# Audio tower layer: convolution, batch norm, attention, then top-16 multi-head attention

A Trainium2 kernel in raw Bass, and a series of changes to it. Each change is traced through the code, then its result is given.

The kernel first convolves all batches into `hT` and derives the batch-norm scale and bias. It then runs numbered periods `j`, in which 48 steps per batch (8 heads by 6 query tiles) pass through a pipeline of scores, top-16 search, penalty, masked transposed scores, exponential and head product, each at a fixed lag. In the same periods the "front" of the next batch (layer norms, single-head attention, positional convolution, q/k/v) and the "end" of the current one run, with their tensor-engine work as jobs in slots "F" and "G": the tensor engine fills a PSUM bank and the scalar engine copies it out one period later. Jobs are counted by `s_full` and `s_drain`, steps by semaphores such as `s_sc`, `s_wT`, `s_pv` and `s_o`. Inside the loop the two slots use the two banks of `pair[3]`, and the head product `obank` takes the last 128 columns of the "G" bank.

## The inputs

The reference program's inputs, by name, type and shape:

~~~text
x: float32 [8, 750, 128]
L0_tok_W: float32 [128, 640]
L0_tok_b: float32 [128]
L0_tok_gamma: float32 [128]
L0_tok_beta: float32 [128]
L0_attn_Wq: float32 [128, 128]
L0_attn_bq: float32 [128]
L0_attn_Wk: float32 [128, 128]
L0_attn_bk: float32 [128]
L0_ffn_pos_w: float32 [128, 1, 3]
L0_ffn_pos_b: float32 [128]
L0_ffn_qkv_w: float32 [384, 128]
L0_ffn_qkv_b: float32 [384]
L0_ffn_wo_w: float32 [128, 128]
L0_ffn_wo_b: float32 [128]
~~~

## The kernel

This version passes the check below.

~~~python
from contextlib import ExitStack
import concourse.bass as bass
from concourse import mybir
P = 128
F32 = mybir.dt.float32
BF16 = mybir.dt.bfloat16
ALU = mybir.AluOpType
ACT = mybir.ActivationFunctionType
AX = mybir.AxisListType
S_AT = (15, 18, 21, 24, 27, 30)
MAX_AT = tuple(j + 2 for j in S_AT)
EXP_AT = tuple(j + 3 for j in S_AT)
P_AT = tuple(j + 4 for j in S_AT)
A_AT = tuple(j + 5 for j in S_AT)
Y_AT = A_AT[-1] + 2
FRONT = {(8, "F"): "h_rows0", (8, "G"): "h_rows1", (12, "F"): "xn_cols0", (12, "G"): "xn_cols1",
         (13, "F"): "q0", (13, "G"): "q1", (14, "F"): "k0", (14, "G"): "k1",
         (Y_AT + 2, "F"): "y_cols0", (Y_AT + 2, "G"): "y_cols1", (Y_AT + 5, "F"): "qh0", (Y_AT + 5, "G"): "qh1",
         (Y_AT + 6, "F"): "kh0", (Y_AT + 6, "G"): "kh1", (Y_AT + 7, "F"): "v0", (Y_AT + 7, "G"): "v1"}
for _t in range(6):
    FRONT |= {(S_AT[_t], "F"): f"S0.{_t}", (S_AT[_t], "G"): f"S1.{_t}",
              (P_AT[_t], "F"): f"P0.{_t}", (P_AT[_t], "G"): f"P1.{_t}", (A_AT[_t], "G"): f"A0.{_t}"}
END = {(53, "F"): "o_cols0", (53, "G"): "o_cols1", (54, "F"): "out0", (54, "G"): "out1"}
SLOT = {name: slot for (_, slot), name in (FRONT | END).items()}
FRONT_NO = {name: n for n, (_, name) in enumerate(sorted(FRONT.items()))}
END_NO = {name: n for n, (_, name) in enumerate(sorted(END.items()))}
FIRST, LAST_PERIOD = 8, 56
def audio_tower_kernel(nc: bass.Bass, x, tok_W, tok_b, tok_gamma, tok_beta, attn_Wq, attn_bq, attn_Wk, attn_bk,
                       pos_w, pos_b, qkv_w, qkv_b, wo_w, wo_b, out):
    B, T, C = x.shape
    TAPS = tok_W.shape[1] // C
    N = T - TAPS + 1
    H2 = N // 2
    NT = -(-N // P)
    NP = NT * P
    LAST = N - (NT - 1) * P
    XR = T // NT
    HEADS = 8
    D = C // HEADS
    DA = D + 1
    SCALE = float(C) ** -0.5
    EPS = 1e-5
    WEIGHT_LOADS = 16
    TPB = HEADS * NT
    BIG = float(2.0 ** 80)
    assert N == 2 * H2 and XR * NT == T and C == P and H2 <= 512 and NT == 6 and B % 2 == 0
    PAIRS = ((0, 0), (0, 1), (0, 2), (1, 0), (1, 1), (2, 0))
    RQ = len(PAIRS) * D
    NF, NE = len(FRONT), len(END)
    qk_parts = nc.dram_tensor("qk_parts", [B, 2, 3, C, NP], BF16, kind="Internal").ap()
    def front_no(fb, name):
        n = FRONT_NO[name]
        return n if isinstance(fb, int) and fb == 0 else (NF + NE) * fb - NE + n
    def end_no(b, name):
        before = 0 if isinstance(b, int) and b == B - 1 else NF
        return (NF + NE) * (b + 1) - NE + before + END_NO[name]
    with ExitStack() as ctx:
        def sb(name, shape, dt=F32):
            return ctx.enter_context(nc.sbuf_tensor(name, shape, dt))
        def sem(name):
            return ctx.enter_context(nc.semaphore(name))
        pair = [ctx.enter_context(nc.psum_tensor(f"pair{i}", [P, 2, 512], F32)) for i in range(4)]
        ident = sb("ident", [P, P])
        ident_bf = sb("ident_bf", [P, P], BF16)
        neg_big = sb("neg_big", [P, P], BF16)
        W_rows = sb("W_rows", [P, TAPS, P])
        W_cols = sb("W_cols", [P, TAPS, P])
        Wq_sb = sb("Wq_sb", [P, P])
        Wk_sb = sb("Wk_sb", [P, P])
        qkv_rows = sb("qkv_rows", [P, 3, P])
        qkv_cols = sb("qkv_cols", [P, 3, P])
        wo_rows = sb("wo_rows", [P, P])
        wo_cols = sb("wo_cols", [P, P])
        vec = sb("vec", [P, 6])
        qkvb = sb("qkvb", [P, 2, 1])
        posw = sb("posw", [P, 3])
        vb_row = sb("vb_row", [P, C])
        wob_row = sb("wob_row", [P, C])
        bq_s = sb("bq_s", [P, 1])
        q2b_s = sb("q2b_s", [P, 1])
        posw1 = sb("posw1", [P, 1])
        real = sb("real", [P, NT])
        neg_half = sb("neg_half", [P, NT])
        x_sb = sb("x_sb", [P, 2, NT, P])
        xT = sb("xT", [P, 2, T])
        hT = sb("hT", [P, B, NP])
        stats = sb("stats", [P, B, 2, 6])
        tok_mv = sb("tok_mv", [P, 2])
        tok_ve = sb("tok_ve", [P, 1])
        tok_rstd = sb("tok_rstd", [P, 1])
        bn_scale = sb("bn_scale", [P, 1])
        bn_tmp = sb("bn_tmp", [P, 1])
        bn_bias = sb("bn_bias", [P, 1])
        hb = sb("hb", [P, NP])
        h1 = sb("h1", [P, NT, P])
        h2 = sb("h2", [P, NT, P])
        ln_stats = sb("ln_stats", [P, NT, 6])
        ln_mv = sb("ln_mv", [P, NT, 2])
        ln_ve = sb("ln_ve", [P, NT])
        ln_pow = sb("ln_pow", [P, NT])
        ln_rstd = sb("ln_rstd", [P, NT])
        xn = sb("xn", [P, NT, P])
        xnT = sb("xnT", [P, NP])
        qT = sb("qT", [P, NP])
        kT = sb("kT", [P, N])
        att_sc = sb("att_sc", [P, N])
        neg_max = sb("neg_max", [P, 1])
        prob = sb("prob", [P, NP])
        row_sum = sb("row_sum", [P, 1])
        row_inv = sb("row_inv", [P, 2])
        probT = sb("probT", [P, NT, P])
        att = sb("att", [P, P])
        yn = sb("yn", [P, NT, P])
        yT = sb("yT", [P, NP + 1])
        y2a = sb("y2a", [P, N])
        y2b = sb("y2b", [P, N])
        y2T = sb("y2T", [P, NP])
        qf = sb("qf", [P, 2, N])
        rem = sb("rem", [P, 2, N])
        parts = sb("parts", [P, 2, 3, NP], BF16)
        v_rows = sb("v_rows", [P, NT, P])
        v_aug = sb("v_aug", [P, B, NT, HEADS, DA])
        stack = sb("stack", [P, 2, 2, NP], BF16)
        top_a = sb("top_a", [P, 2, 8])
        top_b = sb("top_b", [P, 2, 8])
        rest = sb("rest", [P, 2, H2])
        shift = sb("shift", [P, 2, RQ + 1], BF16)
        pen = sb("pen", [P, 2, NP], BF16)
        wT = sb("wT", [P, 2, 2, 3 * P])
        o_raw = sb("o_raw", [P, B, NT, HEADS * DA])
        o_inv = sb("o_inv", [P, NT, HEADS])
        o_n = sb("o_n", [P, NT, HEADS, D])
        oT = sb("oT", [P, NP])
        proj = sb("proj", [P, NT, P])
        res = sb("res", [P, NT, P])
        s_w = sem("weights_loaded")
        s_xin = [sem(f"x_loaded{u}") for u in range(2)]
        s_mem = sem("memsets_done")
        s_id0 = sem("ident_zeroed")
        s_id = sem("ident_ready")
        s_wt = sem("weight_transposes")
        s_wc = sem("weight_copies")
        s_small = sem("small_constants")
        s_xps = sem("x_transposed")
        s_xT = sem("xT_in_sbuf")
        s_conv = sem("conv_products")
        s_h = sem("h_in_sbuf")
        s_bst = sem("batch_stats")
        s_bagg = sem("bn_chain")
        s_bpow = sem("bn_rstd")
        s_bn = sem("bn_affine_ready")
        s_full = sem("job_done")
        s_drain = sem("job_copied_out")
        s_hb = sem("h_normalised")
        s_lst = sem("ln_stats_done")
        s_lmv = sem("ln_mv_done")
        s_lve = sem("ln_var_eps")
        s_lpow = sem("ln_power")
        s_lrs = sem("ln_rstd_done")
        s_xn = sem("xn_ready")
        s_yn = sem("yn_ready")
        s_nmax = sem("attn_max")
        s_prob = sem("attn_probs")
        s_rinv = sem("attn_inverse")
        s_h2 = sem("h2_tiles")
        s_resid = sem("residual_with_bias")
        s_y2a = sem("pos_conv_step1")
        s_y2b = sem("pos_conv_step2")
        s_y2 = sem("y2T_ready")
        s_p1 = sem("qk_part1")
        s_rem = sem("qk_remainder")
        s_p2 = sem("qk_part2")
        s_p3 = sem("qk_part3")
        s_stored = sem("parts_in_dram")
        s_seen = sem("parts_seen")
        s_v = sem("values_ready")
        s_stack = [sem(f"stack{u}_loaded") for u in range(2)]
        s_sc = sem("scores_ready")
        s_ta = sem("top_a_found")
        s_rest = sem("rest_ready")
        s_tb = sem("top_b_found")
        s_shift = sem("shift_ready")
        s_ones = sem("row_of_ones")
        s_row = sem("shift_row")
        s_rowc = sem("shift_row_in_stack")
        s_pen = sem("penalty_ready")
        s_st = sem("masked_scoresT")
        s_wT = sem("weightsT_ready")
        s_pv = sem("head_output")
        s_o = sem("o_raw_ready")
        s_oinv = sem("o_inverse")
        s_on = sem("o_normalised")
        s_res = sem("result_ready")
        s_out = sem("result_stored")
        def halves(ap):
            return ap.rearrange("p (h n) -> p h n", h=2)
        def copied(eng, number):
            eng.wait_ge(s_drain, number + 1)
        def periods(eng_period, eng):
            for j in range(FIRST, TPB):
                eng_period(-1, j, front=0)
            for j in range(FIRST):
                eng_period(0, j, front=None)
            with eng.Fori(0, B - 1) as b:
                for j in range(FIRST, LAST_PERIOD):
                    eng_period(b, j, front=b + 1)
            for j in range(FIRST, LAST_PERIOD):
                eng_period(B - 1, j, front=None)
        def begun(b):
            return not (isinstance(b, int) and b < 0)
        def steps(b, j, lag):
            i = j - lag
            if isinstance(b, int) and (b < 0 or (b == 0 and i < 0) or (b == B - 1 and i >= TPB)):
                return None, None
            return i, b * TPB + i
        def job_at(b, j, slot, front):
            if front is not None and (j, slot) in FRONT:
                return FRONT[j, slot], front, front_no(front, FRONT[j, slot])
            if begun(b) and (j, slot) in END:
                return END[j, slot], b, end_no(b, END[j, slot])
            return None, None, None
        def job_bank(front, name):
            if isinstance(front, int):
                return pair[FRONT_NO[name] // 2 % 2][:, FRONT_NO[name] % 2, :], 4
            numbers = FRONT_NO if name in FRONT_NO else END_NO
            back = [numbers[name] - n for other, n in numbers.items() if SLOT[other] == SLOT[name] and n < numbers[name]]
            return pair[3][:, "FG".index(SLOT[name]), :], min(back, default=1)
        def values_from(h):
            return max(0, DA * (h + 1) - P)
        def apart(ins):
            return ins.wait_op(s_id0, 2, "sem-ge")
        block = ctx.enter_context(nc.Block())
        @block.sync
        def _(sp):
            for dst, src in (
                (W_rows[:], tok_W.rearrange("o (c f) -> o c f", c=TAPS)),
                (Wq_sb[:], attn_Wq), (Wk_sb[:], attn_Wk),
                (qkv_rows[:], qkv_w.rearrange("(j o) i -> o j i", j=3)),
                (wo_rows[:], wo_w),
                (posw[:], pos_w.rearrange("c a k -> c (a k)")),
                (vb_row[:], qkv_b[2 * C:3 * C].partition_broadcast(P)),
                (wob_row[:], wo_b.partition_broadcast(P)),
            ):
                sp.dma_start(dst, src).then_inc(s_w, 16)
            for j in range(2):
                sp.dma_start(qkvb[:, j, :], qkv_b[C * j:C * (j + 1)].rearrange("(p a) -> p a", a=1)).then_inc(s_w, 16)
            for i, v in enumerate((tok_b, tok_gamma, tok_beta, attn_bq, attn_bk, pos_b)):
                sp.dma_start(vec[:, i:i + 1], v.rearrange("(p a) -> p a", a=1)).then_inc(s_w, 16)
            for u in range(2):
                sp.dma_start(x_sb[0:XR, u], x[u].rearrange("(t p) f -> p t f", p=XR)).then_inc(s_xin[u], 16)
            with sp.Fori(1, B // 2) as p:
                for u in range(2):
                    sp.wait_ge(s_xps, 2 * p + u - 1)
                    sp.dma_start(x_sb[0:XR, u], x[2 * p + u].rearrange("(t p) f -> p t f", p=XR)
                                 ).then_inc(s_xin[u], 16)
            def store_parts(fb):
                for w in range(2):
                    sp.wait_ge(s_p1, 4 * fb + 2 * w + 2)
                    sp.dma_start(qk_parts[fb, w, 0], parts[:, w, 0, :]).then_inc(s_stored, 16)
                for w in range(2):
                    sp.wait_ge(s_p2, 2 * fb + w + 1)
                    sp.dma_start(qk_parts[fb, w, 1], parts[:, w, 1, :]).then_inc(s_stored, 16)
                for w in range(2):
                    sp.wait_ge(s_p3, 2 * fb + w + 1)
                    sp.dma_start(qk_parts[fb, w, 2], parts[:, w, 2, :]).then_inc(s_stored, 16)
            def load_stack(b, h):
                u, fb = h % 2, b + h // HEADS
                if h % HEADS == 0:
                    sp.wait_ge(s_stored, 96 * (fb + 1))
                    sp.sem_inc(s_seen, 1)
                if not (isinstance(b, int) and b == 0 and h < 2):
                    sp.wait_ge(s_st, b * TPB + NT * (h - 1))
                c = D * (h % HEADS)
                for i, (row, times) in enumerate(((0, 3), (3, 2), (5, 1))):
                    sp.dma_start(stack[D * row:D * (row + times), u, 0, :],
                                 qk_parts[fb, 0, i:i + 1, c:c + D, :].broadcast_to([times, D, NP])
                                 ).then_inc(s_stack[u], 16)
                for row, count in ((0, 3), (3, 2), (5, 1)):
                    sp.dma_start(stack[D * row:D * (row + count), u, 1, :], qk_parts[fb, 1, 0:count, c:c + D, :]
                                 ).then_inc(s_stack[u], 16)
            def batch(b):
                for h in range(2, HEADS):
                    load_stack(b, h)
                if not isinstance(b, int):
                    store_parts(b + 1)
                    load_stack(b, HEADS)
                    load_stack(b, HEADS + 1)
                sp.wait_ge(s_res, 2 * b + 2)
                sp.dma_start(out[b, 0:(NT - 1) * P, :].rearrange("(t p) c -> p t c", p=P), res[:, 0:NT - 1, :]
                             ).then_inc(s_out, 16)
                sp.dma_start(out[b, (NT - 1) * P:N, :], res[0:LAST, NT - 1, :]).then_inc(s_out, 16)
            sp.sem_inc(s_out, 16)
            store_parts(0)
            load_stack(0, 0)
            load_stack(0, 1)
            with sp.Fori(0, B - 1) as b:
                batch(b)
            batch(B - 1)
            sp.wait_ge(s_out, 32 * B + 16)
            sp.wait_ge(s_stored, 96 * B)
        @block.gpsimd
        def _(pool):
            nc.gpsimd.memset(ident[:], 0.0).then_inc(s_id0, 1)
            nc.gpsimd.memset(ident_bf[:], 0.0).then_inc(s_id0, 1)
            nc.gpsimd.memset(neg_big[:], 0.0).then_inc(s_id0, 1)
            pool.wait_ge(s_id0, 3)
            nc.gpsimd.affine_select(out=neg_big[:], in_=neg_big[:], compare_op=ALU.not_equal, fill=-BIG,
                                    base=0, pattern=[[-1, P]], channel_multiplier=1).then_inc(s_id, 1)
            nc.gpsimd.affine_select(out=ident[:], in_=ident[:], compare_op=ALU.not_equal, fill=1.0,
                                    base=0, pattern=[[-1, P]], channel_multiplier=1).then_inc(s_id, 1)
            nc.gpsimd.affine_select(out=ident_bf[:], in_=ident_bf[:], compare_op=ALU.not_equal, fill=1.0,
                                    base=0, pattern=[[-1, P]], channel_multiplier=1).then_inc(s_id, 1)
            nc.gpsimd.memset(shift[:], 0.0).then_inc(s_mem, 1)
            nc.gpsimd.memset(real[:], 1.0).then_inc(s_mem, 1)
            nc.gpsimd.memset(neg_half[:], -0.5).then_inc(s_mem, 1)
            nc.gpsimd.memset(hb[:, N:NP], 0.0).then_inc(s_mem, 1)
            nc.gpsimd.memset(qT[:, N:NP], 0.0).then_inc(s_mem, 1)
            nc.gpsimd.memset(prob[:, N:NP], 0.0).then_inc(s_mem, 1)
            nc.gpsimd.memset(yT[:, 0:1], 0.0).then_inc(s_mem, 1)
            nc.gpsimd.memset(y2T[:, N:NP], 0.0).then_inc(s_mem, 1)
            nc.gpsimd.memset(parts[:, :, :, N:NP], 0.0).then_inc(s_mem, 1)
            nc.gpsimd.memset(pen[:, :, N:NP], 1.0).then_inc(s_mem, 1)
            nc.gpsimd.memset(v_aug[:, :, :, :, D:DA], 1.0).then_inc(s_mem, 1)
            pool.wait_ge(s_mem, 11)
            nc.gpsimd.affine_select(out=real[:], in_=real[:], compare_op=ALU.is_ge, fill=0.0, base=N - 1,
                                    pattern=[[-P, NT]], channel_multiplier=-1).then_inc(s_mem, 1)
            pool.wait_ge(s_w, 16 * WEIGHT_LOADS)
            nc.gpsimd.tensor_scalar(bq_s[:], vec[:, 3:4], SCALE, None, ALU.mult).then_inc(s_small, 1)
            nc.gpsimd.tensor_scalar(q2b_s[:], qkvb[:, 0, :], SCALE, None, ALU.mult).then_inc(s_small, 1)
            nc.gpsimd.tensor_scalar(posw1[:], posw[:, 1:2], 1.0, None, ALU.add).then_inc(s_small, 1)
            pool.wait_ge(s_bagg, 2)
            nc.gpsimd.tensor_tensor(tok_rstd[:], tok_ve[:], neg_half[:, 0:1], ALU.pow).then_inc(s_bpow, 1)
            pool.wait_ge(s_mem, 12)
            pool.wait_ge(s_small, 3)
            def front_ops(j, fb):
                for ln, at in ((0, 10), (1, Y_AT)):
                    if j == at:
                        pool.wait_ge(s_lmv, NT * (2 * fb + ln + 1))
                        apart(nc.gpsimd.tensor_scalar(ln_ve[:], ln_mv[:, :, 1], EPS, None, ALU.add)).then_inc(s_lve, 1)
                        pool.wait_ge(s_lve, 2 * fb + ln + 1)
                        nc.gpsimd.tensor_tensor(ln_pow[:], ln_ve[:], neg_half[:], ALU.pow).then_inc(s_lpow, 1)
                        pool.wait_ge(s_lpow, 2 * fb + ln + 1)
                        nc.gpsimd.tensor_tensor(ln_rstd[:], ln_pow[:], real[:], ALU.mult).then_inc(s_lrs, 1)
                if j - 1 in A_AT:
                    t = A_AT.index(j - 1)
                    copied(pool, front_no(fb, f"A0.{t}"))
                    nc.gpsimd.tensor_tensor(h2[:, t, :], att[:], h1[:, t, :], ALU.add).then_inc(s_h2, 1)
                if j == Y_AT + 1:
                    pool.wait_ge(s_h2, NT * fb + NT)
                    for t in range(NT):
                        nc.gpsimd.tensor_tensor(hT[:, fb, P * t:P * (t + 1)], h2[:, t, :], wob_row[:], ALU.add
                                                ).then_inc(s_resid, 1)
                for w, name, at in ((0, "qh1", Y_AT + 6), (1, "kh1", Y_AT + 7)):
                    if j == at:
                        copied(pool, front_no(fb, name))
                        nc.gpsimd.tensor_tensor(rem[:, w, :], qf[:, w, :], parts[:, w, 0, 0:N], ALU.subtract
                                                ).then_inc(s_rem, 1)
                    if j == at + 1:
                        pool.wait_ge(s_rem, 2 * fb + w + 1)
                        pool.wait_ge(s_p2, 2 * fb + w + 1)
                        nc.gpsimd.tensor_tensor(parts[:, w, 2, 0:N], rem[:, w, :], parts[:, w, 1, 0:N], ALU.subtract
                                                ).then_inc(s_p3, 1)
                if j in (Y_AT + 8, Y_AT + 9):
                    f = j - Y_AT - 8
                    copied(pool, front_no(fb, "v1"))
                    for t in range(3 * f, 3 * f + 3):
                        nc.gpsimd.tensor_tensor(v_aug[:, fb, t, :, 0:D], v_rows[:, t, :].rearrange("p (h d) -> p h d", d=D),
                                                vb_row[:].rearrange("p (h d) -> p h d", d=D), ALU.add).then_inc(s_v, 1)
            def period(b, j, front):
                i, n = steps(b, j, 1)
                if i is not None:
                    s = i % 2
                    pool.wait_ge(s_ta, n + 1)
                    if not (isinstance(b, int) and b == 0 and i < 2):
                        pool.wait_ge(s_row, n - 1)
                    apart(nc.gpsimd.tensor_scalar(shift[:, s, RQ:RQ + 1], top_a[:, s, 0:1], -1.0, None, ALU.mult)
                          ).then_inc(s_shift, 1)
                if front is not None:
                    front_ops(j, front)
                if begun(b) and j in (55,):
                    copied(pool, end_no(b, "out1"))
                    pool.wait_ge(s_out, 32 * b + 16)
                    for f in range(2):
                        nc.gpsimd.tensor_tensor(res[:, 3 * f:3 * f + 3, :].rearrange("p t c -> p (t c)"),
                                                proj[:, 3 * f:3 * f + 3, :].rearrange("p t c -> p (t c)"),
                                                hT[:, b, 3 * P * f:3 * P * (f + 1)], ALU.add).then_inc(s_res, 1)
            periods(period, pool)
        @block.tensor
        def _(pe):
            def mm(o, l, r, start=True, stop=True):
                return nc.tensor.matmul(o, lhsT=l, rhs=r, start=start, stop=stop, skip_group_check=True)
            pe.wait_ge(s_w, 16 * WEIGHT_LOADS)
            pe.wait_ge(s_id, 3)
            for c in range(TAPS):
                last = nc.tensor.transpose(pair[0][:, c // 3, P * (c % 3):P * (c % 3 + 1)], W_rows[:, c, :], ident[:])
            last.then_inc(s_wt, 1)
            for j in range(3):
                nc.tensor.transpose(pair[1][:, 0, P * j:P * (j + 1)], qkv_rows[:, j, :], ident[:])
            nc.tensor.transpose(pair[1][:, 1, 0:P], wo_rows[:], ident[:]).then_inc(s_wt, 1)
            pe.wait_ge(s_wc, 4)
            def tok(p, first):
                for u in range(2):
                    pe.wait_ge(s_xin[u], 16 * (p + 1))
                    if not first:
                        pe.wait_ge(s_xT, 2 * p + u - 1)
                    for t in range(NT):
                        last = nc.tensor.transpose(pair[u][:, t // 3, XR * (t % 3):XR * (t % 3 + 1)],
                                                   x_sb[0:XR, u, t, :], ident[0:XR, 0:XR])
                    last.then_inc(s_xps, 1)
                for u in range(2):
                    pe.wait_ge(s_xT, 2 * p + u + 1)
                    if not first:
                        pe.wait_ge(s_h, 2 * p + u - 1)
                    for f in range(2):
                        for c in range(TAPS):
                            last = mm(pair[2 + u][:, f, 0:H2], W_cols[:, c, :], xT[:, u, H2 * f + c:H2 * f + c + H2],
                                      c == 0, c == TAPS - 1)
                    last.then_inc(s_conv, 1)
            tok(0, True)
            with pe.Fori(1, B // 2) as p:
                tok(p, False)
            pe.wait_ge(s_xT, B)
            pe.wait_ge(s_h, B)
            obank = pair[3][:, 1, 3 * P:4 * P]
            def turn(bank, blocks, src):
                for n, t in enumerate(blocks):
                    last = nc.tensor.transpose(bank[:, P * n:P * (n + 1)], src(t), ident[:])
                return last
            HALF = (range(0, 3), range(3, NT))
            def job(b, j, slot, front):
                name, fb, number = job_at(b, j, slot, front)
                if name is None:
                    return
                kind = name.split(".")[0][:-1]
                bank, back = job_bank(front, name)
                i, n = steps(b, j, 4)
                if slot == "G" and i is not None:
                    pe.wait_ge(s_o, n + 1)
                if name in ("q0", "S0.0", "out0") or kind == "A":
                    pe.wait_ge(s_drain, number)
                elif not isinstance(number, int) or number >= back:
                    pe.wait_ge(s_drain, number - back + 1)
                half = int(name.split(".")[0][-1])
                t = int(name.split(".")[1]) if "." in name else None
                tokens = slice(H2 * half, H2 * (half + 1))
                if kind == "h_rows":
                    pe.wait_ge(s_hb, fb + 1)
                    last = turn(bank, HALF[half], lambda t: hb[:, P * t:P * (t + 1)])
                elif kind == "xn_cols":
                    pe.wait_ge(s_xn, fb + 1)
                    last = turn(bank, HALF[half], lambda t: xn[:, t, :])
                elif kind == "q":
                    last = mm(bank[:, 0:H2], Wq_sb[:], xnT[:, tokens])
                elif kind == "k":
                    last = mm(bank[:, 0:H2], Wk_sb[:], xnT[:, tokens])
                elif kind == "S":
                    last = mm(bank[:, 0:H2], qT[:, P * t:P * (t + 1)], kT[:, tokens])
                elif kind == "P":
                    pe.wait_ge(s_prob, NT * fb + t + 1)
                    last = turn(bank, HALF[half], lambda j: prob[:, P * j:P * (j + 1)])
                elif kind == "A":
                    for k in range(NT):
                        last = mm(bank[:, 0:P], probT[:, k, :], xn[:, k, :], k == 0, k == NT - 1)
                elif kind == "y_cols":
                    pe.wait_ge(s_yn, fb + 1)
                    last = turn(bank, HALF[half], lambda t: yn[:, t, :])
                elif kind in ("qh", "kh"):
                    pe.wait_ge(s_y2, fb + 1)
                    last = mm(bank[:, 0:H2], qkv_cols[:, ("qh", "kh").index(kind), :], y2T[:, tokens])
                elif kind == "v":
                    for n, k in enumerate(HALF[half]):
                        last = mm(bank[:, P * n:P * (n + 1)], y2T[:, P * k:P * (k + 1)], qkv_cols[:, 2, :])
                elif kind == "o_cols":
                    pe.wait_ge(s_on, fb + 1)
                    last = turn(bank, HALF[half], lambda t: o_n[:, t, :, :].rearrange("p h d -> p (h d)"))
                elif kind == "out":
                    for n, k in enumerate(HALF[half]):
                        last = mm(bank[:, P * n:P * (n + 1)], oT[:, P * k:P * (k + 1)], wo_cols[:])
                last.then_inc(s_full, 1)
            def period(b, j, front):
                i, n = steps(b, j, 0)
                if i is not None:
                    s, u = i % 2, (i // NT) % 2
                    if i % NT == 0:
                        pe.wait_ge(s_stack[u], 96 * (b * (HEADS // 2) + i // (2 * NT) + 1))
                    if isinstance(b, int) and b == 0 and i == 0:
                        pe.wait_ge(s_ones, 1)
                        pe.wait_ge(s_drain, NF)
                    if not (isinstance(b, int) and b == 0 and i < 2):
                        pe.wait_ge(s_pen, n - 1)
                    for f in range(2):
                        last = mm(pair[s][:, f, 0:H2], stack[0:RQ, u, 0, P * (i % NT):P * (i % NT + 1)],
                                  stack[0:RQ, u, 1, H2 * f:H2 * (f + 1)])
                    last.then_inc(s_sc, 1)
                job(b, j, "F", front)
                i, n = steps(b, j, 2)
                if i is not None:
                    s, u = i % 2, (i // NT) % 2
                    pe.wait_ge(s_rowc, n + 1)
                    pe.wait_ge(s_pen, n + 1)
                    if not (isinstance(b, int) and b == 0 and i < 1):
                        pe.wait_ge(s_wT, n)
                    for f in range(2):
                        o = pair[2][:, f, :]
                        for k in range(3):
                            keys = slice(P * (3 * f + k), P * (3 * f + k + 1))
                            dst = o[:, P * k:P * (k + 1)]
                            mm(dst, stack[0:RQ + 1, u, 1, keys], stack[0:RQ + 1, u, 0, P * (i % NT):P * (i % NT + 1)],
                               True, False)
                            last = mm(dst, pen[:, s, keys], neg_big[:], False, True)
                    last.then_inc(s_st, 1)
                i, n = steps(b, j, 1)
                if i is not None:
                    pe.wait_ge(s_shift, n + 1)
                    pe.wait_ge(s_rest, n + 1)
                    mm(pair[i % 2][0:RQ + 1, 0, 3 * P:4 * P], shift[:, i % 2, :], ident_bf[:]).then_inc(s_row, 1)
                job(b, j, "G", front)
                i, n = steps(b, j, 3)
                if i is not None:
                    s, u = i % 2, (i // NT) % 2
                    if i % TPB == 0:
                        pe.wait_ge(s_v, NT * (b + i // TPB + 1))
                    pe.wait_ge(s_wT, n + 1)
                    if not (isinstance(b, int) and b == 0 and i < 1):
                        pe.wait_ge(s_o, n)
                    name, _, number = job_at(b, j - 1, "G", front)
                    if name is not None:
                        copied(pe, number)
                    first = values_from((i // NT) % HEADS)
                    for k in range(NT):
                        last = mm(obank, wT[:, s, k // 3, P * (k % 3):P * (k % 3 + 1)],
                                  v_aug[:, b + i // TPB, k, :, :].rearrange("p h d -> p (h d)")[:, first:first + P],
                                  k == 0, k == NT - 1)
                    last.then_inc(s_pv, 1)
            periods(period, pe)
        @block.scalar
        def _(act):
            act.wait_ge(s_wt, 2)
            nc.scalar.activation(W_cols[:, 0:3, :], pair[0][:, 0, 0:3 * P], ACT.Copy).then_inc(s_wc, 1)
            nc.scalar.activation(W_cols[:, 3:TAPS, :], pair[0][:, 1, 0:(TAPS - 3) * P], ACT.Copy).then_inc(s_wc, 1)
            nc.scalar.activation(qkv_cols[:], pair[1][:, 0, 0:3 * P], ACT.Copy).then_inc(s_wc, 1)
            nc.scalar.activation(wo_cols[:], pair[1][:, 1, 0:P], ACT.Copy).then_inc(s_wc, 1)
            def tok(p, first):
                for u in range(2):
                    act.wait_ge(s_xps, 2 * p + u + 1)
                    if not first:
                        act.wait_ge(s_conv, 2 * p + u - 1)
                    nc.scalar.activation(halves(xT[:, u, :]), pair[u][:, :, 0:T // 2], ACT.Copy).then_inc(s_xT, 1)
                for u in range(2):
                    act.wait_ge(s_conv, 2 * p + u + 1)
                    nc.scalar.activation(halves(hT[:, 2 * p + u, 0:N]), pair[2 + u][:, :, 0:H2], ACT.Relu,
                                         bias=vec[:, 0:1]).then_inc(s_h, 1)
            tok(0, True)
            with act.Fori(1, B // 2) as p:
                tok(p, False)
            act.wait_ge(s_bn, 1)
            act.wait_ge(s_small, 3)
            act.wait_ge(s_mem, 12)
            def copy_out(b, j, slot, front):
                name, fb, number = job_at(b, j, slot, front)
                if name is None:
                    return
                act.wait_ge(s_full, number + 1)
                bank, _ = job_bank(front, name)
                kind = name.split(".")[0][:-1]
                half = int(name.split(".")[0][-1])
                t = int(name.split(".")[1]) if "." in name else None
                tokens = slice(H2 * half, H2 * (half + 1))
                tiles = slice(3 * half, 3 * half + 3)
                width = 3 * P
                at = width * half
                wide, product = bank[:, 0:width], bank[:, 0:H2]
                if kind == "h_rows":
                    ins = nc.scalar.activation(h1[:, tiles, :], wide, ACT.Copy)
                elif kind == "xn_cols":
                    ins = nc.scalar.activation(xnT[:, at:at + width], wide, ACT.Copy)
                elif kind == "q":
                    ins = nc.scalar.activation(qT[:, tokens], product, ACT.Identity, bias=bq_s[:], scale=SCALE)
                elif kind == "k":
                    ins = nc.scalar.activation(kT[:, tokens], product, ACT.Identity, bias=vec[:, 4:5])
                elif kind == "S":
                    if half == 0 and not (isinstance(fb, int) and t == 0):
                        act.wait_ge(s_prob, NT * fb + t)
                    ins = nc.scalar.activation(att_sc[:, tokens], product, ACT.Copy)
                elif kind == "P":
                    ins = nc.scalar.activation(probT[:, tiles, :], wide, ACT.Copy)
                elif kind == "A":
                    act.wait_ge(s_rinv, NT * fb + t + 1)
                    if not (isinstance(fb, int) and t == 0):
                        act.wait_ge(s_h2, NT * fb + t)
                    ins = nc.scalar.activation(att[:], bank[:, 0:P], ACT.Copy, scale=row_inv[:, t % 2:t % 2 + 1])
                elif kind == "y_cols":
                    ins = nc.scalar.activation(yT[:, 1 + at:1 + at + width], wide, ACT.Copy)
                elif kind == "qh":
                    if half == 0 and not isinstance(fb, int):
                        act.wait_ge(s_stored, 96 * fb)
                    nc.scalar.activation(parts[:, 0, 0, tokens], product, ACT.Identity, bias=q2b_s[:], scale=SCALE
                                         ).then_inc(s_p1, 1)
                    ins = nc.scalar.activation(qf[:, 0, tokens], product, ACT.Identity, bias=q2b_s[:], scale=SCALE)
                elif kind == "kh":
                    nc.scalar.activation(parts[:, 1, 0, tokens], product, ACT.Identity, bias=qkvb[:, 1, :]
                                         ).then_inc(s_p1, 1)
                    ins = nc.scalar.activation(qf[:, 1, tokens], product, ACT.Identity, bias=qkvb[:, 1, :])
                elif kind == "v":
                    ins = nc.scalar.activation(v_rows[:, tiles, :], wide, ACT.Copy)
                elif kind == "o_cols":
                    ins = nc.scalar.activation(oT[:, at:at + width], wide, ACT.Copy)
                elif kind == "out":
                    ins = nc.scalar.activation(proj[:, tiles, :], wide, ACT.Copy)
                ins.then_inc(s_drain, 1)
            def period(b, j, front):
                if front is not None and j == FIRST:
                    nc.scalar.activation(hb[:, 0:N], hT[:, front, 0:N], ACT.Identity, bias=bn_bias[:],
                                         scale=bn_scale[:]).then_inc(s_hb, 1)
                i, n = steps(b, j, 2)
                if i is not None:
                    act.wait_ge(s_row, n + 1)
                    nc.scalar.activation(stack[RQ:RQ + 1, (i // NT) % 2, 0, P * (i % NT):P * (i % NT + 1)],
                                         pair[i % 2][RQ:RQ + 1, 0, 3 * P:4 * P], ACT.Copy).then_inc(s_rowc, 1)
                i, n = steps(b, j, 2)
                if i is not None:
                    s = i % 2
                    act.wait_ge(s_tb, n + 1)
                    if not (isinstance(b, int) and b == 0 and i < 2):
                        act.wait_ge(s_st, n - 1)
                    nc.scalar.activation(halves(pen[:, s, 0:N]), pair[s][:, :, 0:H2], ACT.Relu,
                                         bias=top_b[:, s, 7:8], scale=-1.0).then_inc(s_pen, 1)
                copy_out(b, j - 1, "F", front)
                i, n = steps(b, j, 3)
                if i is not None:
                    act.wait_ge(s_st, n + 1)
                    if not (isinstance(b, int) and b == 0 and i < 2):
                        act.wait_ge(s_pv, n - 1)
                    nc.scalar.activation(wT[:, i % 2], pair[2][:, :, 0:3 * P], ACT.Exp).then_inc(s_wT, 1)
                i, n = steps(b, j, 4)
                if i is not None:
                    h = (i // NT) % HEADS
                    at = 3 * P + DA * h - values_from(h)
                    act.wait_ge(s_pv, n + 1)
                    nc.scalar.activation(o_raw[:, b + i // TPB, i % NT, DA * h:DA * (h + 1)],
                                         pair[3][:, 1, at:at + DA], ACT.Copy).then_inc(s_o, 1)
                copy_out(b, j - 1, "G", front)
                if front is not None and j in EXP_AT:
                    t = EXP_AT.index(j)
                    act.wait_ge(s_nmax, NT * front + t + 1)
                    if not (isinstance(front, int) and t == 0):
                        act.wait_ge(s_rinv, NT * front + t)
                    nc.scalar.activation(prob[:, 0:N], att_sc[:], ACT.Exp, bias=neg_max[:],
                                         accum_out=row_sum[:]).then_inc(s_prob, 1)
                if front is not None and j == Y_AT + 3:
                    copied(act, front_no(front, "y_cols1"))
                    nc.scalar.activation(y2a[:], yT[:, 1:N + 1], ACT.Identity, bias=vec[:, 5:6],
                                         scale=posw1[:]).then_inc(s_y2a, 1)
            periods(period, act)
        @block.vector
        def _(dve):
            nc.vector.memset(stack[RQ:RQ + 1, :, 1, :], 1.0).then_inc(s_ones, 1)
            with dve.Fori(0, B // 2) as p:
                for u in range(2):
                    dve.wait_ge(s_h, 2 * p + u + 1)
                    for f in range(2):
                        nc.vector.bn_stats(stats[:, 2 * p + u, f, :], hT[:, 2 * p + u, H2 * f:H2 * (f + 1)]
                                           ).then_inc(s_bst, 1)
            dve.wait_ge(s_bst, 2 * B)
            nc.vector.bn_aggr(tok_mv[:], stats[:].rearrange("p b f s -> p (b f s)")).then_inc(s_bagg, 1)
            dve.wait_ge(s_bagg, 1)
            nc.vector.tensor_scalar(tok_ve[:], tok_mv[:, 1:2], EPS, None, ALU.add).then_inc(s_bagg, 1)
            dve.wait_ge(s_bpow, 1)
            dve.wait_ge(s_w, 16 * WEIGHT_LOADS)
            nc.vector.tensor_tensor(bn_scale[:], tok_rstd[:], vec[:, 1:2], ALU.mult).then_inc(s_bagg, 1)
            dve.wait_ge(s_bagg, 3)
            nc.vector.tensor_tensor(bn_tmp[:], tok_mv[:, 0:1], bn_scale[:], ALU.mult).then_inc(s_bagg, 1)
            dve.wait_ge(s_bagg, 4)
            nc.vector.tensor_tensor(bn_bias[:], vec[:, 2:3], bn_tmp[:], ALU.subtract).then_inc(s_bn, 1)
            dve.wait_ge(s_small, 3)
            def front_ops(j, slot, fb):
                at = j, slot
                for ln, src, dst, stats_at, mv_at, out_at, done in (
                        (0, h1, xn, {(9, "b"): (0, 1, 2), (10, "a"): (3, 4, 5)}, {(10, "b"): range(NT)}, 11, s_xn),
                        (1, h2, yn, {(A_AT[t] + 2, "a"): (t,) for t in range(NT)},
                         {(A_AT[t] + 2, "b"): (t,) for t in range(NT)}, Y_AT + 1, s_yn)):
                    for t in stats_at.get(at, ()):
                        if ln == 0:
                            if t in (0, 3):
                                copied(dve, front_no(fb, f"h_rows{t // 3}"))
                        else:
                            dve.wait_ge(s_h2, NT * fb + t + 1)
                        nc.vector.bn_stats(ln_stats[:, t, :], src[:, t, :]).then_inc(s_lst, 1)
                    for t in mv_at.get(at, ()):
                        dve.wait_ge(s_lst, NT * (2 * fb + ln) + t + 1)
                        apart(nc.vector.bn_aggr(ln_mv[:, t, :], ln_stats[:, t, :])).then_inc(s_lmv, 1)
                    if j == out_at:
                        if slot == "a":
                            dve.wait_ge(s_lmv, NT * (2 * fb + ln + 1))
                            dve.wait_ge(s_lrs, 2 * fb + ln + 1)
                        for t in range(3 * (slot == "b"), 3 * (slot == "b") + 3):
                            last = nc.vector.tensor_scalar(dst[:, t, :], src[:, t, :], ln_mv[:, t, 0:1],
                                                           ln_rstd[:, t:t + 1], ALU.subtract, ALU.mult)
                        if slot == "b":
                            last.then_inc(done, 1)
                if slot == "a" and j in MAX_AT:
                    t = MAX_AT.index(j)
                    copied(dve, front_no(fb, f"S1.{t}"))
                    nc.vector.tensor_reduce(neg_max[:], att_sc[:], AX.X, ALU.max, negate=True).then_inc(s_nmax, 1)
                if slot == "a" and j - 1 in EXP_AT:
                    t = EXP_AT.index(j - 1)
                    dve.wait_ge(s_prob, NT * fb + t + 1)
                    nc.vector.reciprocal(row_inv[:, t % 2:t % 2 + 1], row_sum[:]).then_inc(s_rinv, 1)
                if at == (Y_AT + 4, "a"):
                    dve.wait_ge(s_y2a, fb + 1)
                    nc.vector.scalar_tensor_tensor(y2b[:], yT[:, 0:N], posw[:, 0:1], y2a[:], ALU.mult, ALU.add
                                                   ).then_inc(s_y2b, 1)
                if at == (Y_AT + 4, "b"):
                    dve.wait_ge(s_y2b, fb + 1)
                    nc.vector.scalar_tensor_tensor(y2T[:, 0:N], yT[:, 2:N + 2], posw[:, 2:3], y2b[:],
                                                   ALU.mult, ALU.add).then_inc(s_y2, 1)
                for w, at_w in ((0, (Y_AT + 7, "a")), (1, (Y_AT + 8, "a"))):
                    if at == at_w:
                        dve.wait_ge(s_rem, 2 * fb + w + 1)
                        if w == 0 and not isinstance(fb, int):
                            dve.wait_ge(s_stored, 96 * fb)
                        nc.vector.tensor_copy(parts[:, w, 1, 0:N], rem[:, w, :]).then_inc(s_p2, 1)
            def period(b, j, front):
                i, n = steps(b, j, 1)
                started = not (isinstance(b, int) and b == 0 and i is not None and i < 2)
                if i is not None:
                    s = i % 2
                    scores = pair[s][:, :, 0:H2]
                    dve.wait_ge(s_sc, n + 1)
                    if started:
                        dve.wait_ge(s_shift, n - 1)
                    apart(nc.vector.max(top_a[:, s, :], scores)).then_inc(s_ta, 1)
                if front is not None:
                    front_ops(j, "a", front)
                if begun(b) and j == 52:
                    dve.wait_ge(s_o, (b + 1) * TPB)
                    nc.vector.reciprocal(o_inv[:].rearrange("p t h -> p (t h)"),
                                         o_raw[:, b].rearrange("p t (h d) -> p (t h) d", d=DA)[:, :, D]
                                         ).then_inc(s_oinv, 1)
                if i is not None:
                    dve.wait_ge(s_ta, n + 1)
                    apart(nc.vector.match_replace(rest[:], top_a[:, s, :], scores, -3.0e38)).then_inc(s_rest, 1)
                if front is not None:
                    front_ops(j, "b", front)
                if begun(b) and j == 52:
                    dve.wait_ge(s_oinv, b + 1)
                    nc.vector.tensor_tensor(o_n[:].rearrange("p t h d -> p (t h) d"),
                                            o_raw[:, b].rearrange("p t (h d) -> p (t h) d", d=DA)[:, :, 0:D],
                                            o_inv[:].rearrange("p t h -> p (t h)").unsqueeze(2).broadcast_to(
                                                [P, NT * HEADS, D]), ALU.mult).then_inc(s_on, 1)
                if i is not None:
                    dve.wait_ge(s_rest, n + 1)
                    if started:
                        dve.wait_ge(s_pen, n - 1)
                    apart(nc.vector.max(top_b[:, s, :], rest[:])).then_inc(s_tb, 1)
            periods(period, dve)
_INS = ['x', 'L0_tok_W', 'L0_tok_b', 'L0_tok_gamma', 'L0_tok_beta', 'L0_attn_Wq', 'L0_attn_bq', 'L0_attn_Wk',
        'L0_attn_bk', 'L0_ffn_pos_w', 'L0_ffn_pos_b', 'L0_ffn_qkv_w', 'L0_ffn_qkv_b', 'L0_ffn_wo_w', 'L0_ffn_wo_b']
_OUTS = [((8, 746, 128), 'float32')]
def kernel(**inputs):
    import numpy as _np
    import concourse.bacc as _bacc
    from concourse import mybir as _mybir
    from concourse.bass_utils import run_bass_kernel_spmd as _run
    nc = _bacc.Bacc("TRN2", target_bir_lowering=False, num_devices=1)
    arrays, args = {}, []
    for name in _INS:
        a = _np.ascontiguousarray(inputs[name])
        arrays[f"in_{name}_dram"] = a
        args.append(nc.dram_tensor(f"in_{name}_dram", a.shape, _mybir.dt.from_np(a.dtype), kind="ExternalInput").ap())
    for i, (shape, dtype) in enumerate(_OUTS):
        dt = _mybir.dt.from_np(_np.dtype(dtype))
        args.append(nc.dram_tensor(f"out_{i}_dram", shape, dt, kind="ExternalOutput").ap())
    audio_tower_kernel(nc, *args)
    r = _run(nc, [arrays], core_ids=[0])
    got = tuple(r.results[0][f"out_{i}_dram"] for i in range(len(_OUTS)))
    return got[0]
~~~

## The check

Each version is built for the chip and then run in the instruction-level simulator with its race detector on. The run must end, and the outputs must be finite and agree with the reference within bounds. A version can fail by a data race (a PSUM bank conflict among them), a semaphore race, a deadlock, NaN or inf, wrong values, a read of memory that it has not written, or a refusal by the build. The simulator fills memory that was never written with NaN and refuses most reads of bytes that still belong to an earlier tile.

## Change 1, to the kernel above

~~~diff
--- before.py
+++ after.py
@@ -8,8 +8,8 @@
 ACT = mybir.ActivationFunctionType
 AX = mybir.AxisListType
 S_AT = (15, 18, 21, 24, 27, 30)
-MAX_AT = tuple(j + 2 for j in S_AT)
-EXP_AT = tuple(j + 3 for j in S_AT)
+MAX_AT = tuple(j + 1 for j in S_AT)
+EXP_AT = tuple(j + 2 for j in S_AT)
 P_AT = tuple(j + 4 for j in S_AT)
 A_AT = tuple(j + 5 for j in S_AT)
 Y_AT = A_AT[-1] + 2
@@ -213,12 +213,6 @@
             if isinstance(b, int) and (b < 0 or (b == 0 and i < 0) or (b == B - 1 and i >= TPB)):
                 return None, None
             return i, b * TPB + i
-        def job_at(b, j, slot, front):
-            if front is not None and (j, slot) in FRONT:
-                return FRONT[j, slot], front, front_no(front, FRONT[j, slot])
-            if begun(b) and (j, slot) in END:
-                return END[j, slot], b, end_no(b, END[j, slot])
-            return None, None, None
         def job_bank(front, name):
             if isinstance(front, int):
                 return pair[FRONT_NO[name] // 2 % 2][:, FRONT_NO[name] % 2, :], 4
@@ -428,8 +422,13 @@
                 return last
             HALF = (range(0, 3), range(3, NT))
             def job(b, j, slot, front):
-                name, fb, number = job_at(b, j, slot, front)
-                if name is None:
+                if front is not None and (j, slot) in FRONT:
+                    name, fb = FRONT[j, slot], front
+                    number = front_no(fb, name)
+                elif begun(b) and (j, slot) in END:
+                    name, fb = END[j, slot], b
+                    number = end_no(b, name)
+                else:
                     return
                 kind = name.split(".")[0][:-1]
                 bank, back = job_bank(front, name)
@@ -523,9 +522,6 @@
                     pe.wait_ge(s_wT, n + 1)
                     if not (isinstance(b, int) and b == 0 and i < 1):
                         pe.wait_ge(s_o, n)
-                    name, _, number = job_at(b, j - 1, "G", front)
-                    if name is not None:
-                        copied(pe, number)
                     first = values_from((i // NT) % HEADS)
                     for k in range(NT):
                         last = mm(obank, wT[:, s, k // 3, P * (k % 3):P * (k % 3 + 1)],
@@ -557,8 +553,13 @@
             act.wait_ge(s_small, 3)
             act.wait_ge(s_mem, 12)
             def copy_out(b, j, slot, front):
-                name, fb, number = job_at(b, j, slot, front)
-                if name is None:
+                if front is not None and (j, slot) in FRONT:
+                    name, fb = FRONT[j, slot], front
+                    number = front_no(fb, name)
+                elif begun(b) and (j, slot) in END:
+                    name, fb = END[j, slot], b
+                    number = end_no(b, name)
+                else:
                     return
                 act.wait_ge(s_full, number + 1)
                 bank, _ = job_bank(front, name)
@@ -698,7 +699,7 @@
                                                            ln_rstd[:, t:t + 1], ALU.subtract, ALU.mult)
                         if slot == "b":
                             last.then_inc(done, 1)
-                if slot == "a" and j in MAX_AT:
+                if slot == "b" and j in MAX_AT:
                     t = MAX_AT.index(j)
                     copied(dve, front_no(fb, f"S1.{t}"))
                     nc.vector.tensor_reduce(neg_max[:], att_sc[:], AX.X, ALU.max, negate=True).then_inc(s_nmax, 1)
~~~

The change moves the front attention's row maximum and exponential one period earlier, writes `job_at` out inside `job` and `copy_out`, and drops the tensor engine's `copied` wait before the head product. Two things are to be checked: whether every head product into `obank` stays ordered after the copy-out of the previous period's "G" job, and whether `prob` is fully transposed before the next exponential overwrites it.

Inside the loop a "G" job writes into `pair[3][:, 1, :]`, and `obank = pair[3][:, 1, 3 * P:4 * P]` is columns 384:512 of the same bank. In period 9 of the first trip the scalar engine issues the `wT` exponential of step 6, the `o_raw` copy of step 5, and then `copy_out(b, j - 1, "G", front)`, which reads columns 0:384 for `h_rows1`.

The tensor engine's head product in that period is step 6. It waits for `s_wT` at 7 and `s_o` at 6. The sixth increment of `s_o` is the `o_raw` copy of step 5, one instruction ahead of the `h_rows1` copy. Both waits can pass while that copy still reads, and the product then writes its bank. The Trainium skill's page "PSUM — Partial Sum Buffer" states that two engines on one bank and quadrant collide even at disjoint columns.

`prob` holds: tile 0 is transposed in period 19, and in period 20 `copy_out` waits on `s_full` for `P1.0` before tile 1's exponential is issued. The unordered `obank` write is a data race.

Verdict: it fails with a data race.

Result: the version failed with a data race.

~~~text
PsumBankConflict: PSUM bank conflict (core 0): PE WRITE(pair3) and the earlier Activation READ(pair3) both use PSUM bank 7, partitions 0-31, and nothing orders them: the earlier instruction is Activation instruction #110 and engine PE is only synchronized with Activation instructions through #109. Two engines may not access one 2048-byte PSUM bank within the same 32-partition quadrant at the same time, reads included and whether or not their bytes overlap (here partitions 0-127 on Activation and 0-127 on PE): the bank is one single-ported RAM per partition and the hardware does not arbitrate. On trn2 the NEFF runs to completion and NRT reports TRAINIUM_NC_ERROR_TYPE_PSUM_COLLISION (NRT_EXEC_COMPLETED_WITH_ERR, code 1004), a colliding read can return corrupted data and a colliding Activation or DVE write is mostly dropped; measured for every pairing of a PE write, an Activation read or write and a DVE read or write in one block, clean across quadrants and across banks. Order the two with a semaphore wait, or put them on different banks. (neuron-cc's scheduler fences such pairs, in a pass concourse does not run; Tile serializes the accesses to each PSUM bank.)
[cut]
~~~

## Change 2, to the kernel above

~~~diff
--- before.py
+++ after.py
@@ -8,8 +8,8 @@
 ACT = mybir.ActivationFunctionType
 AX = mybir.AxisListType
 S_AT = (15, 18, 21, 24, 27, 30)
-MAX_AT = tuple(j + 2 for j in S_AT)
-EXP_AT = tuple(j + 3 for j in S_AT)
+MAX_AT = tuple(j + 1 for j in S_AT)
+EXP_AT = tuple(j + 2 for j in S_AT)
 P_AT = tuple(j + 4 for j in S_AT)
 A_AT = tuple(j + 5 for j in S_AT)
 Y_AT = A_AT[-1] + 2
@@ -640,6 +640,12 @@
                     nc.scalar.activation(o_raw[:, b + i // TPB, i % NT, DA * h:DA * (h + 1)],
                                          pair[3][:, 1, at:at + DA], ACT.Copy).then_inc(s_o, 1)
                 copy_out(b, j - 1, "G", front)
+                i, n = steps(b, j, 3)
+                if i is not None:
+                    act.wait_ge(s_st, n + 1)
+                    if not (isinstance(b, int) and b == 0 and i < 2):
+                        act.wait_ge(s_pv, n - 1)
+                    nc.scalar.activation(wT[:, i % 2], pair[2][:, :, 0:3 * P], ACT.Exp).then_inc(s_wT, 1)
                 if front is not None and j in EXP_AT:
                     t = EXP_AT.index(j)
                     act.wait_ge(s_nmax, NT * front + t + 1)
@@ -698,7 +704,7 @@
                                                            ln_rstd[:, t:t + 1], ALU.subtract, ALU.mult)
                         if slot == "b":
                             last.then_inc(done, 1)
-                if slot == "a" and j in MAX_AT:
+                if slot == "b" and j in MAX_AT:
                     t = MAX_AT.index(j)
                     copied(dve, front_no(fb, f"S1.{t}"))
                     nc.vector.tensor_reduce(neg_max[:], att_sc[:], AX.X, ALU.max, negate=True).then_inc(s_nmax, 1)
~~~

The change moves the row maximum and exponential of the front attention one period earlier and issues the `wT` exponential block after `copy_out` of slot "G" as well as before it. Two things are to be checked: whether `att_sc` is complete when the moved `tensor_reduce` reads it, and whether each value of `s_wT` that the tensor engine waits for stands for the step it is about to use.

`S0.t` and `S1.t` are copied out in period `S_AT[t] + 1`, "F" before "G", into columns 0:373 and 373:746 of `att_sc`. `tensor_reduce` stands in slot "b" of that period behind `copied(dve, front_no(fb, f"S1.{t}"))`. `s_drain` rises once per job and `S1.t` is numbered right after `S0.t`, so `att_sc` is complete.

Step 0 of batch 0 reaches its exponential in period 3. `steps` yields no `o_raw` step there and (2, "G") is no job, so the second exponential block directly follows the first. Both write all 768 columns of `wT[:, 0]`. For `i < 2` the second waits only for `s_st` at 1, raised by masked scores that had waited for `s_rowc` and `s_pen` at 1, both from period 2. The Trainium skill's page "ScalarE: Activation LUTs" states that back-to-back ACTIVATEs overlap, so the two writes are unordered: a data race.

`s_wT` also rises twice per step, so the wait of step 1's product for 2 is met by step 0 alone. That fault needs step 1 and is met later.

Verdict: it fails with a data race.

Result: the version failed with a data race.

~~~text
RaceCondition: Single-core race (core 0)
WRITE(wT) without proper synchronization with prior op WRITE(wT) which is Activation instruction #83, but this WRITE is only synchronized with Activation instructions through #80.
Prior Instruction I-5012 : ACT Activation wait:S[masked_scoresT]>=1 out=[dt.float32@wT_set:[[1536, 128], [1, 768]]] in=[dt.float32@pair2_set:[[1024, 128], [512, 2], [1, 384]], 0, 1, 0] func=ActivationFunctionType.Exp  update:S[weightsT_ready]++1
Current Instruction I-5014 : ACT Activation wait:S[masked_scoresT]>=1 out=[dt.float32@wT_set:[[1536, 128], [1, 768]]] in=[dt.float32@pair2_set:[[1024, 128], [512, 2], [1, 384]], 0, 1, 0] func=ActivationFunctionType.Exp  update:S[weightsT_ready]++1
~~~

## Change 3, to the kernel above

~~~diff
--- before.py
+++ after.py
@@ -8,8 +8,8 @@
 ACT = mybir.ActivationFunctionType
 AX = mybir.AxisListType
 S_AT = (15, 18, 21, 24, 27, 30)
-MAX_AT = tuple(j + 2 for j in S_AT)
-EXP_AT = tuple(j + 3 for j in S_AT)
+MAX_AT = tuple(j + 1 for j in S_AT)
+EXP_AT = tuple(j + 2 for j in S_AT)
 P_AT = tuple(j + 4 for j in S_AT)
 A_AT = tuple(j + 5 for j in S_AT)
 Y_AT = A_AT[-1] + 2
@@ -428,8 +428,13 @@
                 return last
             HALF = (range(0, 3), range(3, NT))
             def job(b, j, slot, front):
-                name, fb, number = job_at(b, j, slot, front)
-                if name is None:
+                if front is not None and (j, slot) in FRONT:
+                    name, fb = FRONT[j, slot], front
+                    number = front_no(fb, name)
+                elif begun(b) and (j, slot) in END:
+                    name, fb = END[j, slot], b
+                    number = end_no(b, name)
+                else:
                     return
                 kind = name.split(".")[0][:-1]
                 bank, back = job_bank(front, name)
@@ -698,7 +703,7 @@
                                                            ln_rstd[:, t:t + 1], ALU.subtract, ALU.mult)
                         if slot == "b":
                             last.then_inc(done, 1)
-                if slot == "a" and j in MAX_AT:
+                if slot == "b" and j in MAX_AT:
                     t = MAX_AT.index(j)
                     copied(dve, front_no(fb, f"S1.{t}"))
                     nc.vector.tensor_reduce(neg_max[:], att_sc[:], AX.X, ALU.max, negate=True).then_inc(s_nmax, 1)
~~~

The change moves the front attention's row maximum to vector slot "b" and, with its exponential, one period earlier, and writes the `job_at` selection out inside `job`. Two things are to be checked: whether `prob` and `neg_max` are each read before the next tile overwrites them, and whether `job` still picks the same `name`, `fb` and `number` as the `job_at` calls that remain.

`EXP_AT` is now (17, 20, 23, 26, 29, 32) and `P_AT` stays (19, 22, 25, 28, 31, 34). Tile 0's `prob` is transposed by `P0.0` and `P1.0` in period 19. In period 20 the scalar engine's two `copy_out` calls wait on `s_full` for those jobs, and the exponential of tile 1 stands after both calls, so it overwrites a `prob` already read. `neg_max` of tile 0 is written in period 16 and rewritten in period 19 behind `copied` for `S1.1`. The copy of `S0.1`, counted before that, first waits for `s_prob` at `NT * fb + 1`, so tile 0's exponential has read `neg_max` and `att_sc`. The vector engine's wait in period 16 is met: the scalar engine's copy there needs `s_tb` of step 14, given in vector period 15.

The `if` in `job` tests `front is not None and (j, slot) in FRONT` and takes `front_no`; the `elif` tests `begun(b)` and `END` and takes `end_no`; the `else` returns. These are the three returns of `job_at`, which still serves `copy_out` and the head product, so the job numbers agree.

Verdict: it passes the check.

Result: the version passed the check.

## Change 4, to the kernel above

~~~diff
--- before.py
+++ after.py
@@ -8,8 +8,8 @@
 ACT = mybir.ActivationFunctionType
 AX = mybir.AxisListType
 S_AT = (15, 18, 21, 24, 27, 30)
-MAX_AT = tuple(j + 2 for j in S_AT)
-EXP_AT = tuple(j + 3 for j in S_AT)
+MAX_AT = tuple(j + 1 for j in S_AT)
+EXP_AT = tuple(j + 2 for j in S_AT)
 P_AT = tuple(j + 4 for j in S_AT)
 A_AT = tuple(j + 5 for j in S_AT)
 Y_AT = A_AT[-1] + 2
@@ -588,7 +588,7 @@
                     act.wait_ge(s_rinv, NT * fb + t + 1)
                     if not (isinstance(fb, int) and t == 0):
                         act.wait_ge(s_h2, NT * fb + t)
-                    ins = nc.scalar.activation(att[:], bank[:, 0:P], ACT.Copy, scale=row_inv[:, t % 2:t % 2 + 1])
+                    ins = nc.scalar.activation(att[:], bank[:, 0:P], ACT.Copy, scale=row_inv[:])
                 elif kind == "y_cols":
                     ins = nc.scalar.activation(yT[:, 1 + at:1 + at + width], wide, ACT.Copy)
                 elif kind == "qh":
@@ -612,11 +612,17 @@
                 if front is not None and j == FIRST:
                     nc.scalar.activation(hb[:, 0:N], hT[:, front, 0:N], ACT.Identity, bias=bn_bias[:],
                                          scale=bn_scale[:]).then_inc(s_hb, 1)
+                i, n = steps(b, j, 4)
+                if i is not None:
+                    h = (i // NT) % HEADS
+                    act.wait_ge(s_pv, n + 1)
+                    nc.scalar.activation(o_raw[:, b + i // TPB, i % NT, DA * h:DA * (h + 1)],
+                                         pair[3][:, 1, 0:DA], ACT.Copy).then_inc(s_o, 1)
                 i, n = steps(b, j, 2)
                 if i is not None:
                     act.wait_ge(s_row, n + 1)
                     nc.scalar.activation(stack[RQ:RQ + 1, (i // NT) % 2, 0, P * (i % NT):P * (i % NT + 1)],
-                                         pair[i % 2][RQ:RQ + 1, 0, 3 * P:4 * P], ACT.Copy).then_inc(s_rowc, 1)
+                                         pair[3][RQ:RQ + 1, 1, P:2 * P], ACT.Copy).then_inc(s_rowc, 1)
                 i, n = steps(b, j, 2)
                 if i is not None:
                     s = i % 2
@@ -698,7 +704,7 @@
                                                            ln_rstd[:, t:t + 1], ALU.subtract, ALU.mult)
                         if slot == "b":
                             last.then_inc(done, 1)
-                if slot == "a" and j in MAX_AT:
+                if slot == "b" and j in MAX_AT:
                     t = MAX_AT.index(j)
                     copied(dve, front_no(fb, f"S1.{t}"))
                     nc.vector.tensor_reduce(neg_max[:], att_sc[:], AX.X, ALU.max, negate=True).then_inc(s_nmax, 1)
~~~

The change moves the row maximum and exponential one period earlier, scales `att` by all of `row_inv`, adds an earlier `o_raw` copy, and reads the shift row from `pair[3]`. Two things are to be checked: whether the scale of `att` is one value per partition, belonging to tile `t`, and whether `o_raw` and `stack` are filled from where the tensor engine writes, with `s_o` rising once per step.

`row_inv` is declared as `sb("row_inv", [P, 2])`, and the vector engine's `reciprocal` fills column `t % 2` of it for tile `t`. `row_inv[:]` is therefore two values per partition, one for tile `t` and one for a neighbouring tile. The Trainium skill's page "ScalarE: Activation LUTs" states that an ACTIVATE takes its scale as an immediate or as a `[128,1]` per-partition operand. A two-column operand is neither, and the build refuses the instruction. It meets it early: `periods` opens with `b` at -1 and `front=0`, and period 21 copies out `A0.0`, the job at (20, "G").

For `b < 0`, `steps` returns `None, None`, so the new `o_raw` and shift-row lines have issued nothing by then. They hold further faults. The tensor engine writes the shift row to `pair[i % 2][0:RQ + 1, 0, 3 * P:4 * P]` and the head output to columns 384:512 of `obank`'s bank, while the copies read columns 128:256 and 0:17 of that bank, which "G" jobs fill. `s_o` rises twice per step. Those faults need an execution, which the build never reaches.

Verdict: the build refuses it.

Result: the version was refused by the build.

~~~text
AssertionError: activation scale must be a scalar (free_size=1), got 2
  line 660, in _: periods(period, act)
  line 201, in periods: eng_period(-1, j, front=0)
  line 648, in period: copy_out(b, j - 1, "G", front)
  line 591, in copy_out: ins = nc.scalar.activation(att[:], bank[:, 0:P], ACT.Copy, scale=row_inv[:])
~~~

## Change 5, on top of change 3

~~~diff
--- before.py
+++ after.py
@@ -213,12 +213,6 @@
             if isinstance(b, int) and (b < 0 or (b == 0 and i < 0) or (b == B - 1 and i >= TPB)):
                 return None, None
             return i, b * TPB + i
-        def job_at(b, j, slot, front):
-            if front is not None and (j, slot) in FRONT:
-                return FRONT[j, slot], front, front_no(front, FRONT[j, slot])
-            if begun(b) and (j, slot) in END:
-                return END[j, slot], b, end_no(b, END[j, slot])
-            return None, None, None
         def job_bank(front, name):
             if isinstance(front, int):
                 return pair[FRONT_NO[name] // 2 % 2][:, FRONT_NO[name] % 2, :], 4
@@ -528,9 +522,6 @@
                     pe.wait_ge(s_wT, n + 1)
                     if not (isinstance(b, int) and b == 0 and i < 1):
                         pe.wait_ge(s_o, n)
-                    name, _, number = job_at(b, j - 1, "G", front)
-                    if name is not None:
-                        copied(pe, number)
                     first = values_from((i // NT) % HEADS)
                     for k in range(NT):
                         last = mm(obank, wT[:, s, k // 3, P * (k % 3):P * (k % 3 + 1)],
@@ -562,8 +553,13 @@
             act.wait_ge(s_small, 3)
             act.wait_ge(s_mem, 12)
             def copy_out(b, j, slot, front):
-                name, fb, number = job_at(b, j, slot, front)
-                if name is None:
+                if front is not None and (j, slot) in FRONT:
+                    name, fb = FRONT[j, slot], front
+                    number = front_no(fb, name)
+                elif begun(b) and (j, slot) in END:
+                    name, fb = END[j, slot], b
+                    number = end_no(b, name)
+                else:
                     return
                 act.wait_ge(s_full, number + 1)
                 bank, _ = job_bank(front, name)
@@ -631,12 +627,6 @@
                     nc.scalar.activation(halves(pen[:, s, 0:N]), pair[s][:, :, 0:H2], ACT.Relu,
                                          bias=top_b[:, s, 7:8], scale=-1.0).then_inc(s_pen, 1)
                 copy_out(b, j - 1, "F", front)
-                i, n = steps(b, j, 3)
-                if i is not None:
-                    act.wait_ge(s_st, n + 1)
-                    if not (isinstance(b, int) and b == 0 and i < 2):
-                        act.wait_ge(s_pv, n - 1)
-                    nc.scalar.activation(wT[:, i % 2], pair[2][:, :, 0:3 * P], ACT.Exp).then_inc(s_wT, 1)
                 i, n = steps(b, j, 4)
                 if i is not None:
                     h = (i // NT) % HEADS
@@ -645,6 +635,12 @@
                     nc.scalar.activation(o_raw[:, b + i // TPB, i % NT, DA * h:DA * (h + 1)],
                                          pair[3][:, 1, at:at + DA], ACT.Copy).then_inc(s_o, 1)
                 copy_out(b, j - 1, "G", front)
+                i, n = steps(b, j, 3)
+                if i is not None:
+                    act.wait_ge(s_st, n + 1)
+                    if not (isinstance(b, int) and b == 0 and i < 2):
+                        act.wait_ge(s_pv, n - 1)
+                    nc.scalar.activation(wT[:, i % 2], pair[2][:, :, 0:3 * P], ACT.Exp).then_inc(s_wT, 1)
                 if front is not None and j in EXP_AT:
                     t = EXP_AT.index(j)
                     act.wait_ge(s_nmax, NT * front + t + 1)
~~~

The change removes `job_at`, writes its selection out in `copy_out`, drops the tensor engine's `copied` wait before the head product, and moves the `wT` exponential after `copy_out` of slot "G". Two things are to be checked: whether the wait on `s_wT` orders each `obank` product after the previous period's "G" copy-out, and whether the waits on `s_wT`, `s_full`, `s_pv` and `s_o` form no cycle.

In scalar period `j` the order is now the `o_raw` copy of step `j - 4`, `copy_out(b, j - 1, "G", front)`, then the `wT` exponential of step `j - 3`. The tensor engine's head product in period `j` is also step `j - 3` and waits for `s_wT` at `n + 1`, the increment of that exponential, one per step. The scalar queue is strict FIFO, so the increment stands behind the "G" copy of period `j - 1`, and `obank` is written after the bank was read. Product and exponential use the same `steps(b, j, 3)`, so each product has its exponential. `copy_out` repeats the selection that `job` makes, so both use the same number.

Scalar period `j` waits on `s_full` for the jobs of period `j - 1`, `s_pv` for step `j - 4` and `s_st` for step `j - 3`, all issued in tensor period `j - 1`. That tensor period waits on `s_wT` through step `j - 4` and `s_o` through step `j - 5`, both from scalar period `j - 1`. Each round trip thus goes back one period, so no circle closes.

Verdict: it passes the check.

Result: the version passed the check.
